# Cross-attention, rotary grouped attention and a ternary-weight gated feed-forward block

A Trainium2 kernel in Tile, and a series of changes to it. Each change is traced through the code, then its result is given.

The kernel runs a cross-attention phase over 32 `Unit` objects, a rotary self-attention phase over eight `Tile2` objects, and a gated feed-forward phase with ternary weights and quantized activations. Almost all SBUF data lives in one large tile, `arena`, cut into fixed regions by `place`, so a region is reused at different times under different names. PSUM comes from small pools with one buffer per tag: `ps_t` with `t0` and `t1`, `ps_m` with `m0` and `m1`, and a wider pool that is closed and replaced, the last time by `ps_g`, which has four buffers. Inside `tc.manual_schedule()` the order of the code is the order of issue, and queued work in `fillers` is slotted in by `fill()` so that TensorE stays busy beside the softmax steps. The framework adds every semaphore from the reads and writes it traces, so a value is right only where its write stands before its read in the code.

## The inputs

The reference program's inputs, by name, type and shape:

~~~text
x: float32 [16, 64, 1024]
ctx_4096: float32 [16, 1024, 1024]
L0_xattn_Wq: float32 [1024, 1024]
L0_xattn_Wk: float32 [1024, 256]
L0_xattn_Wv: float32 [1024, 256]
L0_xattn_Wo: float32 [1024, 1024]
L0_attn_wq: float32 [1024, 1024]
L0_attn_bq: float32 [1024]
L0_attn_wk: float32 [1024, 256]
L0_attn_bk: float32 [256]
L0_attn_wv: float32 [1024, 256]
L0_attn_bv: float32 [256]
L0_ffn_w_gate: float32 [2752, 1024]
L0_ffn_w_up: float32 [2752, 1024]
L0_ffn_w_down: float32 [1024, 2752]
L0_ffn_s_gate: float32 [1]
L0_ffn_s_up: float32 [1]
L0_ffn_s_down: float32 [1]
~~~

## The kernel

This version passes the check below. Parts that the changes do not touch are left out, as marked.

~~~python
import math
from contextlib import ExitStack
import numpy as np
import concourse.bass as bass
import concourse.tile as tile
from concourse import bass_isa, mybir
from concourse.masks import make_identity
from concourse._compat import with_exitstack
F32 = mybir.dt.float32
BF = mybir.dt.bfloat16
F8 = mybir.dt.float8e4
AF = mybir.ActivationFunctionType
ALU = mybir.AluOpType
AX = mybir.AxisListType
PSUM = bass.MemoryType.PSUM
DRAM = bass.MemoryType.DRAM
P = 128
DIM = 1024
B = 16
NQ = 64
NK = 1024
NT = B * NQ // P
KC = DIM // P
HD = 32
KVD = 256
INTER = 2752
NCH = 8
CW = INTER // NCH
NIC = (INTER + P - 1) // P
LAST = INTER - (NIC - 1) * P
NW = INTER * DIM
EPS = 1e-5
SCALE = HD ** -0.5
SQRT7 = math.sqrt(7.0)
MAGIC = 12582912.0
ARENA = 201.125
# ... lines 37 to 58 left out
):
    nc = tc.nc
    const = ctx.enter_context(tc.tile_pool(name="const", bufs=1))
    small = ctx.enter_context(tc.tile_pool(name="small", bufs=6))
    arenap = ctx.enter_context(tc.tile_pool(name="arena", bufs=1))
    ps_t = ctx.enter_context(tc.tile_pool(name="ps_t", bufs=1, space=PSUM))
    ps_m = ctx.enter_context(tc.tile_pool(name="ps_m", bufs=1, space=PSUM))
    ps_w_closed = ExitStack()
    ps_w = ps_w_closed.enter_context(tc.tile_pool(name="ps_w", bufs=1, space=PSUM))
    turns = {"t": 0, "m": 0, "four": 0}
    def t_tile(shape, dtype, name, n=None):
        turns["t"] ^= 1
        n = turns["t"] if n is None else n
        return ps_t.tile(shape, dtype, tag=f"t{n}", name=name)
    def m_tile(name):
        turns["m"] ^= 1
        return ps_m.tile([P, 512], F32, tag=f"m{turns['m']}", name=name)
    def four_tile(name):
        turns["four"] = (turns["four"] + 1) % 4
        if turns["four"] < 2:
            return ps_m.tile([P, 512], F32, tag=f"m{turns['four']}", name=name)
        return t_tile([P, 512], F32, name, turns["four"] - 2)
    def bank(n, name):
        if n == 2:
            return t_tile([P, 512], F32, name, 1)
        return ps_m.tile([P, 512], F32, tag=f"m{n}", name=name)
    arena = arenap.tile([P, int(ARENA * 256)], F32, name="arena")
    def place(kb, shape, dtype=F32):
        first, n = round(kb * 256), math.prod(shape) * mybir.dt.size(dtype)
        a = arena[:, first : first + (n + 3) // 4]
        if dtype != F32:
            a = a.bitcast(dtype)
        a = a[:, : math.prod(shape)]
        if len(shape) > 1:
            names = [f"a{i}" for i in range(len(shape))]
            sizes = dict(zip(names[1:], shape[1:]))
            a = a.rearrange(f"p ({' '.join(names)}) -> p {' '.join(names)}", **sizes)
        return a
    class Ring:
        def __init__(self, *kbs):
            self.kbs, self.n = kbs, 0
        def next(self, shape, dtype=F32):
            kb = self.kbs[self.n % len(self.kbs)]
            self.n += 1
            return place(kb, shape, dtype)
    ident = const.tile([P, P], F32, name="ident")
    make_identity(nc, ident)
    ident_b = const.tile([P, P], BF, name="ident_b")
    neg_half = const.tile([P, 1], F32, name="neg_half")
    nc.gpsimd.memset(neg_half, -0.5)
    ones = const.tile([P, HD], F32, name="ones")
    nc.vector.memset(ones, 1.0)
    pick = const.tile([P, 2, HD], F32, name="pick")
# ... lines 112 to 114 left out
    minus = const.tile([P, P], BF, name="minus")
    nc.vector.memset(minus, -1.0)
    bq_sb = const.tile([P, 8], F32, name="bq_sb")
    bk_sb = const.tile([P, 2], F32, name="bk_sb")
    asum = const.tile([P, 3, 2 * NCH], F32, name="asum")
    tot = const.tile([P, 3], F32, name="tot")
    wmean = const.tile([P, 3], F32, name="wmean")
    inverse = const.tile([P, 3], F32, name="inverse")
    magic = const.tile([P, 2], F32, name="magic")
    for i, c in enumerate((MAGIC, -MAGIC)):
        nc.vector.memset(magic[:, i : i + 1], c)
    wscale = const.tile([P, 3], F32, name="wscale")
    beta = const.tile([P, NT], F32, name="beta")
    cgate = const.tile([P, NT], F32, name="cgate")
    cup = const.tile([P, NT], F32, name="cup")
    dram = ctx.enter_context(tc.tile_pool(name="dram", bufs=1, space=DRAM))
    ternary = [
        [dram.tile([P, INTER], F8, name=f"ternary{m}_{c}") for c in range(NCH)] for m in range(2)
    ]
    ternary_d = dram.tile([NCH, P, INTER], F8, name="ternary2")
    ternary.append([ternary_d[c] for c in range(NCH)])
    spilled = [dram.tile([P, DIM], F32, name=f"spilled{t}") for t in range(NT)]
    results = [dram.tile([P, DIM], F32, name=f"results{t}") for t in range(NT - 2)]
    tops2 = [dram.tile([2, 2048], F32, name=f"tops2_{i}") for i in range(2)]
    tops = [dram.tile([1, 1024], F32, name=f"tops{i}") for i in range(2)]
# ... lines 140 to 147 left out
    def layernorm_scale(src, name):
        stats = small.tile([P, 2, 6], F32, tag="stats", name=f"st_{name}")
        for i in range(2):
            nc.vector.bn_stats(stats[:, i, :], src[:, bass.ts(i, 512)])
        mv = small.tile([P, 2], F32, tag="mv", name=f"mv_{name}")
        nc.vector.bn_aggr(mv, stats.rearrange("p a b -> p (a b)"))
        ve = small.tile([P, 1], F32, tag="ve", name=f"ve_{name}")
        nc.vector.tensor_scalar_add(ve, mv[:, 1:2], EPS)
        rstd = small.tile([P, 1], F32, tag="rstd", name=f"rs_{name}")
# ... lines 157 to 180 left out
    def load_x(dst, t):
        nc.sync.dma_start(dst, x[bass.ts(t, P), :])
    def load(src):
        st = stream.next([KC, 512])
        nc.sync.dma_start(st, src)
        return st
    def load_queries(st, src, engine, pieces):
        n = 4 // pieces
        for i in range(pieces):
            engine.dma_start(st[:, i * n : (i + 1) * n], src[:, i * n : (i + 1) * n])
        return st
    def matmul_steps(out, lhsT, rhs, done, pieces=2):
        made = []
        def piece(i):
            if i == 0:
                made.append(out())
            for k in range(i * KC // pieces, (i + 1) * KC // pieces):
                nc.tensor.matmul(
                    made[0], lhsT=lhsT(k), rhs=rhs(k), start=(k == 0), stop=(k == KC - 1)
                )
            if i == pieces - 1:
                done(made[0])
# ... lines 203 to 230 left out
    def tt_tile(name):
        return t_tile([P, 512], F32, name)
    n1T = [[place(kb + 8 * i, [4, 512]) for i in range(2)] for kb in (48, 64)]
    n1s = x1
    def transpose1(t):
        cols = bass.ts(t % 4, P)
        dst = [a[:, :, cols] for a in n1T[t // 4]]
        transposed(dst, n1s[t], f"n1p_{t}", tt_tile, ("act", "act"))
# ... lines 239 to 249 left out
    def load_context(b, h):
        ctx_halves[b, h] = load(ctxT[b, h])
# ... lines 252 to 262 left out
        def values(h, kt):
            ps = m_tile(f"v_{b}_{h}_{kt}")
            for k in range(KC):
                nc.tensor.matmul(
                    ps[:, :KVD],
                    lhsT=ctx_halves[b, h][:, k, bass.ts(kt, P)],
                    rhs=wkvs[:, k, KVD:],
                    start=(k == 0),
                    stop=(k == KC - 1),
                )
            nc.scalar.copy(v[:, h * 4 + kt, :], ps[:, :KVD])
# ... lines 274 to 285 left out
    def quarter(b, h, i):
        return ctxT[b, h, :, 4 * i : 4 * i + 4, :]
    def begin_chain(b):
        nc.sync.dma_start(chained, quarter(b, 1, 0))
    def begin_pair(b):
        nc.sync.dma_start(paired, quarter(b, 1, 0))
    def add_to_chain(b, h, i):
        nc.gpsimd.dma_start(chained, quarter(b, h, i), accum_op=ALU.add)
    def add_to_pair(b):
        nc.gpsimd.dma_start(paired, quarter(b, 0, 0), accum_op=ALU.add)
    later = []
    def project_fast(b):
# ... lines 298 to 307 left out
        whole = lambda h, i: ctx_halves[b, h][:, 4 * i : 4 * i + 4, :]
        def product(name, n, weights, what, done, first=True):
            def piece(i):
                if i == 0 and first:
                    held[n] = bank(n, f"{name}_{b}")
                for k in (2 * i, 2 * i + 1):
                    nc.tensor.matmul(
                        held[n],
                        lhsT=weights[:, k, :],
                        rhs=what()[:, k, :],
                        start=(first and k == 0),
                        stop=(k == 3),
                        skip_group_check=not first,
                    )
                if i == 1:
                    done(held[n])
            return [lambda: piece(0), lambda: piece(1)]
        def values(h, kts, n):
            def piece(i):
                if i == 0:
                    held[n] = bank(n, f"v_{b}_{h}_{kts[0]}")
                at, half = divmod(i, 2)
                for k in range(4 * half, 4 * half + 4):
                    nc.tensor.matmul(
                        held[n][:, bass.ts(at, KVD)],
                        lhsT=ctx_halves[b, h][:, k, bass.ts(kts[at], P)],
                        rhs=wkvs[:, k, KVD:],
                        start=(k == 0),
                        stop=(k == KC - 1),
                    )
                if i == 2 * len(kts) - 1:
                    nc.scalar.copy(
                        v[:, h * 4 + kts[0] : h * 4 + kts[-1] + 1, :],
                        held[n].rearrange("p (k c) -> p k c", c=KVD)[:, : len(kts)],
                    )
            return [lambda i=i: piece(i) for i in range(2 * len(kts))]
        def copy(out):
            return lambda ps: nc.scalar.copy(out, ps)
        def after_z7(ps):
            nc.vector.tensor_tensor(k21, ps, k12, ALU.subtract)
            nc.gpsimd.tensor_tensor(k22, k21, k22, ALU.subtract)
# ... lines 349 to 369 left out
    def project_first(kT, v):
        keys = [m_tile(f"k_first_{g}") for g in range(2)]
        vs = [ps_w.tile([P, 2, 2, 256], F32, tag=f"w{h}", name=f"v_first_{h}") for h in range(2)]
# ... lines 373 to 394 left out
    HALF = INTER // 2
    pieces_of_w = [(m, c) for m in range(3) for c in range(2 * NCH)]
    loaded = []
    def half_of(a, c):
        return a[:, (c % 2) * HALF : (c % 2 + 1) * HALF]
    def weight_source(m, c):
        whole = wd_flat[c // 2] if m == 2 else (wg, wu)[m][c // 2].rearrange("p k o -> p (k o)")
        return half_of(whole, c)
# ... lines 403 to 423 left out
    def thresholds():
        nc.vector.tensor_reduce(tot, asum, AX.X, ALU.add)
        nc.gpsimd.partition_all_reduce(wmean, tot, P, bass_isa.ReduceOp.add)
# ... lines 427 to 433 left out
    def in_parts(to, m):
        rest = small.tile([P, 32], F32, tag="rest")
# ... lines 436 to 440 left out
    class Unit:
        def __init__(self, n, kT, v):
            self.n, self.b, self.g, self.kT, self.v = n, n // 2, n % 2, kT, v
            self.pts = []
        def by_key(self, i):
            ws = [
                ps_w.tile([P, 2, 2, 256], F32, tag=f"w{h}", name=f"t_{self.n}_{i}_{h}")
                for h in range(2)
            ]
            for a in range(2):
                for jj in range(4):
                    rows = bass.ts(jj, HD)
                    nc.tensor.matmul(
                        ws[jj // 2][:, jj % 2, a, :],
                        lhsT=self.kT[rows, self.g, bass.ts(i * 2 + a, P)],
                        rhs=two_tiles[self.b // 2 % 2][rows, self.g, self.b % 2, :],
                        start=True,
                        stop=True,
                    )
            pt = p_ring.next([4, 2, 256])
            self.pts.append(pt)
            for turn in range(2):
                mine, other = turn, 1 - turn
                nc.scalar.copy(pt[:, 2 * mine : 2 * mine + 2], ws[mine])
                m = most[:, bass.ts(other, 512)].rearrange("p (j c) -> p j c", j=2)
                w = ws[other]
                if i == 0:
                    nc.vector.tensor_reduce(m, w.rearrange("p j a c -> p j c a"), AX.X, ALU.max)
                else:
                    for a in range(2):
                        nc.vector.tensor_tensor(m, w[:, :, a], m, ALU.max)
        def reduce(self):
            nc.vector.transpose(blocks, most)
            top = small.tile([P, HD], F32, tag="top", name=f"top_{self.n}")
# ... lines 475 to 482 left out
        def spread(self):
            row = tops[self.n % 2]
            nc.sync.dma_start(row.rearrange("o (n c) -> (o n) c", n=HD), turned_top[0:HD])
            nc.sync.dma_start(shift_by, tops[self.n % 2].to_broadcast([P, 1024]))
        def exponentials(self, i):
            pt = self.pts[i]
            by = shift_by.rearrange("p (j c) -> p j c", j=4)[:, :, None, :]
            nc.vector.tensor_tensor(pt, pt, by.to_broadcast([P, 4, 2, 256]), ALU.subtract)
            nc.scalar.activation(pt, pt, AF.Exp)
# ... lines 492 to 498 left out
        def values(self, waves):
            if waves[0] == 0:
                self.po = t_tile([P, 512], F32, f"o_{self.n}", 0)
            for i in waves:
                for a in range(2):
                    kt = i * 2 + a
                    for jj in range(4):
                        nc.tensor.matmul(
                            self.po[bass.ts(jj, HD), 0:256],
                            lhsT=self.v[:, kt, bass.ts(self.g * 4 + jj, HD)],
                            rhs=self.pts[i][:, jj, a, :],
                            start=(kt == 0),
                            stop=(kt == 7),
                        )
        def finish(self):
            for jj in range(4):
                nc.tensor.matmul(
                    self.po[bass.ts(jj, HD), 256:512],
                    lhsT=ones,
                    rhs=acc[:, jj, :],
                    start=True,
                    stop=True,
                )
# ... lines 522 to 533 left out
    def project_out(t, h):
        cols = bass.ts(h, 512)
        return matmul_steps(
            lambda: m_tile(f"wo_{t}_{h}"),
            lambda k: outputs[t][:, k // 4, k % 4, :],
            lambda k: wos[h][:, k, :],
            lambda ps: nc.vector.tensor_tensor(xs[t][:, cols], ps, xs[t][:, cols], ALU.add),
            pieces=4,
        )
    n2T = [[place(kb, [4, 512]) for kb in kbs] for kbs in ((136, 144), (48, 56))]
    n2_ring = Ring(180, 176)
    n2s = {}
    kT2 = place(112, [2, B, NQ])
# ... lines 547 to 551 left out
    turned2 = place(199, [4, HD])
    p2_ring = Ring(136, 144)
    biased_ring = Ring(172, 174)
    turned_ring = Ring(168, 170)
    rope_sb = place(192.25, [2 * NQ])
    bv_sb = place(192.75, [KVD])
    wkvs2 = place(32, [KC, 512])
    wqs2 = []
    swap = [(i + HD // 2) % HD for i in range(HD)]
    def norm2(t):
        n2s[t] = n2_ring.next([DIM])
        for step in layernorm(n2s[t], xs[t], f"n2_{t}"):
            step()
    def transpose2(t, tile):
        half, tl = t // 4, t % 4
        cols = bass.ts(tl, P)
        transposed([a[:, :, cols] for a in n2T[half]], n2s[t], f"n2p_{t}", tile, ("act", "dve"))
    def rotary(dst, ps, bias):
        split = lambda a: a.rearrange("p (b q) -> p b q", q=NQ)
        cos, sin = (
            rope_sb[:, None, i * NQ : (i + 1) * NQ].to_broadcast([P, 8, NQ]) for i in range(2)
        )
        biased, turned = biased_ring.next([512]), turned_ring.next([512])
        nc.scalar.activation(biased, ps, AF.Identity, bias=bias)
        nc.vector.stream_shuffle(turned, biased, swap)
        nc.vector.tensor_tensor(split(turned), split(turned), sin, ALU.mult)
        nc.gpsimd.tensor_tensor(split(biased), split(biased), cos, ALU.mult)
        nc.gpsimd.tensor_tensor(dst, split(biased), split(turned), ALU.add)
    def project2(half, tile):
        bs = slice(half * 8, half * 8 + 8)
        def chunk(name, dst, w, col, bias):
            return matmul_steps(
                lambda: tile(f"{name}_{half}"),
                lambda k: w(k, col),
                lambda k: n2T[half][k // 4][:, k % 4, :],
                lambda ps: rotary(dst, ps, bias),
            )
        def values(tl):
            ps = tile(f"v2_{half}_{tl}")
            for k in range(KC):
                nc.tensor.matmul(
                    ps[:, :KVD],
                    lhsT=n2T[half][k // 4][:, k % 4, bass.ts(tl, P)],
                    rhs=wkvs2[:, k, KVD:],
                    start=(k == 0),
                    stop=(k == KC - 1),
                )
            nc.vector.tensor_tensor(v2[:, half * 4 + tl, :], ps[:, :KVD], bv_sb, ALU.add)
        steps = []
        kv_weight = lambda k, g: wkvs2[:, k, bass.ts(g, P)]
        for g in range(2):
            steps += chunk(f"k2_{g}", kT2[:, g, bs, :], kv_weight, g, bk_sb[:, g : g + 1])
        steps += [lambda tl=tl: values(tl) for tl in range(4)]
        for g in range(2):
            for r in range(4):
                n = g * 4 + r
                steps += chunk(
                    f"q2_{n}",
                    queries[g][:, bs, r, :],
# ... lines 611 to 613 left out
                )
        return steps
    class Tile2:
        def __init__(self, t, w):
            self.t, self.w = t, w
        def by_key(self):
            t = self.t
            s = self.w.rearrange("p j (g c) -> p j g c", g=2)
            for g in range(2):
                for b2 in range(2):
                    for jj in range(4):
                        rows = bass.ts(jj, HD)
                        b = 2 * t + b2
                        nc.tensor.matmul(
                            s[bass.ts(b2, NQ), jj, g, :],
                            lhsT=kT2[rows, g, b, :],
                            rhs=qa[g][rows, bass.ts(b, 256)],
                            start=True,
                            stop=True,
                        )
            self.p = p2_ring.next([4, 2, 256])
            self.flat = self.p.rearrange("p j g c -> p (j g c)")
            for i in range(2):
                nc.scalar.copy(
                    self.flat[:, bass.ts(i, 1024)],
                    self.w[:, 2 * i : 2 * i + 2].rearrange("p j c -> p (j c)"),
                )
            self.top = small.tile([P, 2 * HD], F32, tag="top2", name=f"top2_{t}")
        def maxima(self, i):
            cols = bass.ts(i, 1024)
            nc.vector.transpose(blocks2[:, cols], self.flat[:, cols])
            nc.vector.tensor_reduce(
                self.top[:, bass.ts(i, HD)],
                blocks2[:, cols].rearrange("p (b k) -> p b k", k=HD),
                AX.X,
                ALU.max,
            )
        def row(self):
            for q in range(4):
                for i in range(2):
                    nc.vector.transpose(
                        quarters2[0:HD, q // 2 * 2 + i, q % 2, :],
                        self.top[bass.ts(q, HD), bass.ts(i, HD)],
                    )
            nc.vector.tensor_reduce(
                turned2[0:HD], quarters2[0:HD].rearrange("p n q c -> p n c q"), AX.X, ALU.max
            )
            rows = tops2[self.t % 2]
            nc.sync.dma_start(
                rows.rearrange("b (i p c) -> p (b i) c", i=2, c=HD), turned2[0:HD]
            )
            for b2 in range(2):
                nc.sync.dma_start(
                    shift2[bass.ts(b2, NQ)], rows[b2 : b2 + 1].to_broadcast([NQ, 2048])
                )
        def subtract(self):
            nc.vector.tensor_tensor(self.flat, self.flat, shift2, ALU.subtract)
        def exponentials(self):
            nc.scalar.activation(self.flat, self.flat, AF.Exp, scale=SCALE)
        def values(self):
            t, p, w = self.t, self.p, self.w
            for g in range(2):
                for jj in range(4):
                    for b2 in range(2):
                        rows = bass.ts(b2, NQ)
                        nc.tensor.matmul(
                            w[bass.ts(jj, HD), b2, bass.ts(g, 256)],
                            lhsT=v2[rows, t, bass.ts(g * 4 + jj, HD)],
                            rhs=p[rows, jj, g, :],
                            start=True,
                            stop=True,
                        )
            for g in range(2):
                for jj in range(4):
                    for b2 in range(2):
                        rows = bass.ts(b2, NQ)
                        nc.tensor.matmul(
                            w[bass.ts(jj, HD), 2 + b2, 0:256],
                            lhsT=pick[rows, g, :],
                            rhs=p[rows, jj, g, :],
                            start=(g == 0),
                            stop=(g == 1),
                        )
            for b2 in range(2):
                nc.scalar.copy(
                    oS[:, :, :, b2, :], w[:, b2].rearrange("p (g r q) -> p g r q", g=2, q=NQ)
                )
            nc.scalar.copy(
                sS.rearrange("p r b q -> p b r q"),
                w[:, 2:4, 0:256].rearrange("p b (r q) -> p b r q", q=NQ),
            )
        def finish(self):
            t, w = self.t, self.w
            flat = lambda a: a.rearrange("p b q -> p (b q)")
            for r in range(4):
                nc.tensor.transpose(w[:, 2, bass.ts(r, P)], flat(sS[:, r]), ident)
            for g in range(2):
                for r in range(4):
                    nc.tensor.transpose(w[:, g, bass.ts(r, P)], flat(oS[:, g, r]), ident)
            rt = small.tile([P, 4, 4, 2], F32, tag="rt", name=f"rt_{t}")
            nc.vector.reciprocal(
                rt, w[:, 2].rearrange("p (r j c) -> p r j c", r=4, j=4)[:, :, :, 0:2]
            )
            done = oS.rearrange("p g r b q -> p g (r b q)")
            for g in range(2):
                nc.vector.tensor_tensor(
                    done[:, g].rearrange("p (j r d) -> p r j d", j=4, r=4),
                    w[:, g].rearrange("p (r j d) -> p r j d", r=4, j=4),
                    rt[:, :, :, g : g + 1].to_broadcast([P, 4, 4, HD]),
                    ALU.mult,
                )
            nc.gpsimd.tensor_tensor(xs[t], xs[t], done.rearrange("p g c -> p (g c)"), ALU.add)
    xn3_at, xq_at = 180, 166
    xqT = [
        place(kb, [KC, P], BF)
        for kb in (176, 178, 193.75, 195.75, 168.5, 170.5, 93.9375, 28)
    ]
    inter = [
        place(kb, [INTER]) for kb in (48, 58.75, 69.5, 80.25, 0, 10.75, 136, 146.75)
    ]
    wb_ring = Ring(32, 34.6875, 37.375, 40.0625, 91.25, 42.75)
    relu_ring = Ring(45.4375, 192.25)
    prod_ring = Ring(172.5, 174)
    wds = [place(112 + c if c < 16 else 6 + c, [DIM], F8) for c in range(NIC)]
    q_ring = Ring(157.5, 162.875)
    qT_ring = Ring(48, 59)
    xq3 = {}
    wbs = {}
    def quantize(t):
        xn = place(xn3_at, [DIM])
        statistics, normalize = layernorm(xn, xs[t], f"n3_{t}")
        b = beta[:, t : t + 1]
        rb = small.tile([P, 1], F32, tag="rb", name=f"rb_{t}")
        def magnitude():
            normalize()
            nc.vector.tensor_reduce(b, xn, AX.X, ALU.add, apply_absolute_value=True)
        def scaled():
            nc.vector.tensor_scalar_mul(b, b, 1.0 / DIM)
            nc.vector.tensor_scalar_add(rb, b, EPS)
            nc.vector.reciprocal(rb, rb)
            nc.vector.tensor_scalar(xn, xn, SQRT7, rb, ALU.mult, ALU.mult)
        def rounded():
            nc.vector.tensor_scalar(xn, xn, -8.0, 7.0, ALU.max, ALU.min)
            xq3[t] = place(xq_at, [DIM], BF)
            nc.vector.tensor_scalar(xq3[t], xn, MAGIC, MAGIC, ALU.add, ALU.subtract)
            nc.gpsimd.tensor_tensor(cgate[:, t : t + 1], b, wscale[:, 0:1], ALU.mult)
            nc.gpsimd.tensor_tensor(cup[:, t : t + 1], b, wscale[:, 1:2], ALU.mult)
        return [statistics, magnitude, scaled, rounded]
    def transpose3(t):
        tp = t_tile([P, KC, P], BF, f"xqp_{t}")
        for k in range(KC):
            nc.tensor.transpose(tp[:, k, :], xq3[t][:, bass.ts(k, P)], ident_b)
        nc.scalar.copy(xqT[t], tp)
    def fetch(n):
        wbs[n] = []
        for i in range(2):
            q = wb_ring.next([KC, CW], F8)
            nc.sync.dma_start(q.rearrange("p k o -> p (k o)"), ternary[i][n % NCH])
            wbs[n].append(q)
    def gate_up(n, t, banks):
        c = n % NCH
        relu, prod = relu_ring.next([CW]), prod_ring.next([CW])
        for i in range(2):
            ps = banks(i)
            for k in range(KC):
                nc.tensor.matmul(
                    ps[:, :CW],
                    lhsT=xqT[t][:, k, :],
                    rhs=wbs[n][i][:, k, :],
                    start=(k == 0),
                    stop=(k == KC - 1),
                )
            if i == 0:
                nc.scalar.activation(relu, ps[:, :CW], AF.Relu, scale=cgate[:, t : t + 1])
        nc.vector.scalar_tensor_tensor(
            prod, ps[:, :CW], cup[:, t : t + 1], relu, ALU.mult, ALU.mult
        )
        nc.gpsimd.tensor_tensor(inter[t][:, bass.ts(c, CW)], prod, relu, ALU.mult)
    cos_down, q8, qTs = {}, {}, {}
    def quantize8(t):
        gamma = small.tile([P, 1], F32, tag="gamma", name=f"gamma_{t}")
        rg = small.tile([P, 1], F32, tag="rg", name=f"rg_{t}")
        def magnitude():
            nc.vector.tensor_reduce(gamma, inter[t], AX.X, ALU.max, apply_absolute_value=True)
            nc.vector.tensor_scalar_add(rg, gamma, EPS)
            nc.vector.reciprocal(rg, rg)
        def scale():
            nc.vector.tensor_scalar(inter[t], inter[t], 127.0, rg, ALU.mult, ALU.mult)
        def rounded():
            q8[t] = q_ring.next([INTER], BF)
            nc.vector.tensor_scalar(q8[t], inter[t], MAGIC, MAGIC, ALU.add, ALU.subtract)
            co = small.tile([P, 1], F32, tag="co", name=f"co_{t}")
            nc.vector.tensor_scalar(co, gamma, 1.0 / 127.0, wscale[:, 2:3], ALU.mult, ALU.mult)
            cos_down[t] = co
        return [magnitude, scale, rounded]
    def fetch_down():
        wd_rows = ternary_d.rearrange("c p f -> (c p f)").rearrange("(i h) -> i h", h=DIM)
        nc.gpsimd.memset(wds[NIC - 1][LAST:], 0.0)
        for c0, c1 in ((0, 16), (16, NIC - 1)):
            nc.sync.dma_start(
                place(112 if c0 == 0 else 22, [c1 - c0, DIM], F8),
                wd_rows[c0 * P : c1 * P].rearrange("(c p) h -> p c h", p=P),
            )
        nc.sync.dma_start(wds[NIC - 1][:LAST], wd_rows[(NIC - 1) * P :])
    def transpose8(t):
        def piece(c0):
            if c0 == 0:
                qTs[t] = qT_ring.next([NIC, P], BF)
                nc.gpsimd.memset(qTs[t][LAST:, NIC - 1, :], 0.0)
            q, qT = q8[t], qTs[t]
            n = min(8, NIC - c0)
            tp = t_tile([P, 8, P], BF, f"qp_{t}_{c0}")
            full = n if c0 + n < NIC else n - 1
            for c in range(full):
                nc.tensor.transpose(tp[:, c, :], q[:, bass.ts(c0 + c, P)], ident_b)
            if full < n:
                nc.tensor.transpose(tp[:LAST, full, :], q[:, (NIC - 1) * P :], ident_b)
            nc.scalar.copy(qT[:, c0 : c0 + full, :], tp[:, :full, :])
            if full < n:
                nc.scalar.copy(qT[:LAST, NIC - 1, :], tp[:LAST, full, :])
        return [lambda c0=c0: piece(c0) for c0 in range(0, NIC, 8)]
    def down(t, h, inside=None):
        cols = bass.ts(h, 512)
        ps = m_tile(f"d_{t}_{h}")
        for c in range(NIC):
            nc.tensor.matmul(
                ps,
                lhsT=qTs[t][:, c, :],
                rhs=wds[c][:, cols],
# ... lines 843 to 847 left out
        nc.vector.scalar_tensor_tensor(
            xs[t][:, cols], ps, cos_down[t], xs[t][:, cols], ALU.mult, ALU.add
        )
        nc.sync.dma_start(out[bass.ts(t, P), cols], xs[t][:, cols])
    fillers = []
    def fill(n=1):
        for _ in range(n):
            if fillers:
                fillers.pop(0)()
    with tc.manual_schedule():
# ... lines 858 to 867 left out
        for t in range(NT // 2):
            key_steps[1][t]()
            transpose1(t)
        unit, last = Unit(0, kT, v), None
        for half in range(2):
            for g in range(2):
                for r in range(4):
# ... lines 875 to 881 left out
                    if half == 1 and g == 1 and r == 2:
                        unit.reduce()
            for t in (2, 3) if half == 0 else ():
                nc.sync.dma_start(spilled[t], place(4 * t, [DIM]))
        unit.spread()
        load_context(1, 0)
        for t in range(4, NT):
            nc.sync.dma_start(spilled[t], place(4 * t, [DIM]))
        fillers += value_steps[1]
        tiles = [(kT, v)]
        for n in range(2 * B):
            b = n // 2
            if n % 2 == 0:
                fill(len(fillers))
                if b == 0:
                    load_context(1, 1)
# ... lines 898 to 901 left out
                elif b + 1 < B:
                    kT, v, steps = project_fast(b + 1)
                    fillers += steps
                if b + 1 < B:
                    tiles.append((kT, v))
                else:
                    for t in range(4):
                        load_x(xs[t], t)
# ... lines 910 to 912 left out
                    for t in (0, 1):
                        for h in range(2):
                            fillers += project_out(t, h)
            following = Unit(n + 1, *tiles[(n + 1) // 2]) if n + 1 < 2 * B else None
            for i in range(4):
                if following:
# ... lines 919 to 927 left out
                if i == 1 and n == 2 * B - 2:
                    nc.sync.dma_start(wkvs2, wkv2)
                fast, odd = 1 <= b < B - 1, n % 2
                if not odd and fast:
                    if i == 2:
                        load_context(b + 1, 1)
# ... lines 934 to 942 left out
                if n % 4 == 0 and 0 <= t < NT - 2:
                    if i == 2:
                        nc.sync.dma_start(results[t], place(4 * (t % 2), [DIM]))
                    if i == 3:
                        nc.sync.dma_start(place(4 * (t % 2), [DIM]), spilled[t + 2])
                if n == 2 * B - 3 and i == 2:
                    for t in (4, 5, 0, 1, 2, 3):
                        nc.sync.dma_start(outputs[t].rearrange("p g r c -> p (g r c)"), results[t])
                fill(2)
                if i == 0 and not odd and fast:
                    add_to_chain(b + 1, 0, 0)
                if i < 3 and (n < 8 or i % 2 == 0 and (n, i) != (8, 0) or odd and i == 1):
                    treat_piece()
                held_back = not odd and fast
                if i in (1, 2) and following:
                    unit.exponentials(2 * i - 2)
                    if i == 1 or not held_back:
                        unit.sums(2 * i - 2)
                if i == 1 and not odd and fast:
                    add_to_pair(b + 1)
                if i == 1 and not following:
                    unit.exponentials(1)
                    unit.sums(1)
                fill(1 if i == 0 and fast else 2)
                if n < 8 and i == 0:
                    treat_piece()
# ... lines 969 to 972 left out
                if i == 1 and odd and b + 2 < B:
                    add_to_chain(b + 2, 1, 1)
                if last and i == 0:
                    last.values((2, 3))
                    last.finish()
                if i == 0 and not following:
                    unit.exponentials(0)
                    unit.sums(0)
                if i in (1, 2) and following:
                    unit.exponentials(2 * i - 1)
                    if i == 2 or not held_back:
                        unit.sums(2 * i - 1)
                while later:
                    later.pop(0)()
                if last and i == 1:
                    last.quotients()
                if i == 1 and not following:
                    for e in (2, 3):
                        unit.exponentials(e)
                        unit.sums(e)
                if i == 2:
                    unit.values((0, 1))
                if i == 3 and not following:
                    unit.values((2, 3))
            if n == 2 * B - 4:
# ... lines 998 to 1001 left out
            if n == 2 * B - 2:
                for t in (6, 7):
                    load_x(xs[t], t)
            last, unit = unit, following
        fill(len(fillers))
        for t in (2, 3):
            for h in range(2):
                fillers += project_out(t, h)
                if t == 2:
                    fillers += [lambda h=h: norm2(h)]
            fillers += [lambda t=t: (transpose2(t - 2, m_tile), norm2(t))]
        fill(9)
        last.finish()
        last.quotients()
        fill(len(fillers))
        for h in range(2):
            fillers += project_out(6, h)
        fillers += [lambda: transpose2(2, m_tile)]
        for h in range(2):
            fillers += project_out(7, h)
        fill(len(fillers))
        transpose2(3, m_tile)
        nc.sync.dma_start(rope_sb, rope)
        nc.sync.dma_start(bv_sb, bv.to_broadcast([P, KVD]))
        for g in range(2):
            wqs2.append(load_queries(stream.next([4, KC, P]), wq2[g], nc.sync, 1))
        for n, step in enumerate(project2(0, m_tile)):
            step()
            if n % 2 == 1 and n < 8:
                norm2(4 + n // 2)
            if n % 2 == 1 and 2 < n < 10:
                transpose2(4 + n // 2 - 1, tt_tile)
        fillers += project2(1, four_tile)
        ps_w_closed.close()
        ps_w2 = ps_w_closed.enter_context(tc.tile_pool(name="ps_w2", bufs=1, space=PSUM))
        w = ps_w2.tile([P, 4, 512], F32, name="w2")
        fill(2)
        two, last = None, None
        for t in range(NT + 1):
            two, last = (Tile2(t, w) if t < NT else None), two
            late = t >= NT // 2
            if t == NT // 2 - 2:
                for n in range(2):
                    fetch(n)
            if t == NT // 2:
                fill(len(fillers))
                fetch(2)
                steps = [(n, tt) for n in range(NCH) for tt in range(NT // 2)]
                steps[:12] = [s for s in steps[:12] if s[1] < 3] + [(n, 3) for n in range(3)]
                def beside(n, tt):
                    gate_up(n, tt, lambda i: four_tile(f"gu_{n}_{tt}_{i}"))
                    if tt == NT // 2 - 1:
                        fetch(n + 3)
                fillers += [lambda s=s: beside(*s) for s in steps]
            if t > 1:
                transpose3(t - 2)
            if t == NT // 2:
                fill(2)
            pieces = quantize(t - 1) if last and two else []
            def piece():
                if pieces:
                    pieces.pop(0)()
            if two:
                two.by_key()
            if last:
                last.subtract()
            fill()
            if last:
                last.exponentials()
            if two:
                two.maxima(0)
            fill()
            if last:
                last.values()
            if two:
                two.maxima(1)
            fill()
            if last:
                last.finish()
            if two:
                two.row()
            for n in range(4):
                if n == 3 and not late and two:
                    break
                fill()
                piece()
            while pieces:
                piece()
        fill(len(fillers))
        pieces = quantize(NT - 1)
        pieces[0]()
        pieces[2:] = [lambda two=pieces[2:]: [piece() for piece in two]]
        steps = [(n, t) for n in range(NCH, 2 * NCH) for t in range(NT // 2, NT)]
        steps[:12] = [s for s in steps[:12] if s[1] < NT - 1] + [s for s in steps[:12] if s[1] == NT - 1]
        beside = {9 + 2 * i: step for i, step in enumerate(sum(map(quantize8, range(4)), []))}
        beside[0] = lambda: (pieces[1](), fetch_down())
        beside[2] = pieces[2]
        beside[6] = lambda: transpose3(NT - 1)
        for t in range(2):
            for i, step in enumerate(transpose8(t)):
                beside[14 + 8 * t + 2 * i] = step
            beside[20 + 8 * t] = lambda t=t: (down(t, 0), down(t, 1))
        more = None
        for i, (n, t) in enumerate(steps):
            if i == 2:
                ps_w_closed.close()
                more = ctx.enter_context(tc.tile_pool(name="ps_g", bufs=4, space=PSUM))
            if more:
                gate_up(n, t, lambda j: more.tile([P, 512], F32, tag="g", name=f"g_{n}_{t}_{j}"))
            else:
                gate_up(n, t, lambda j: m_tile(f"gu_{n}_{t}_{j}"))
            if i in beside:
                beside[i]()
            if t == NT - 1 and n + 3 < 2 * NCH:
                fetch(n + 3)
        for step in transpose8(2):
            step()
        for t in range(2, NT):
            if t + 2 < NT:
                for step in quantize8(t + 2):
                    step()
            down(t, 0)
            following = transpose8(t + 1) if t + 1 < NT else []
            for step in following[:2]:
                step()
            down(t, 1, following[2] if following else None)
def _rope_constants():
    inv = np.float32(1.0) / np.float32(10000.0) ** (
        np.arange(0, HD, 2, dtype=np.float32) / np.float32(HD)
    )
    ang = np.arange(NQ, dtype=np.float32)[:, None] * inv.astype(np.float32)[None, :]
    rows = np.arange(P) % (HD // 2)
    sign = np.where(np.arange(P) % HD < HD // 2, -1.0, 1.0).astype(np.float32)
    cos, sin = np.cos(ang).astype(np.float32), np.sin(ang).astype(np.float32)
    return np.concatenate([cos.T[rows], sin.T[rows] * sign[:, None]], axis=1)
def _query_weights(w):
    return w.reshape(KC, P, 2, 4, 4, HD).transpose(2, 1, 4, 0, 3, 5).reshape(2, P, 4, KC, P)
def _kv_weights(wk, wv):
    return np.concatenate([wk, wv], axis=1).reshape(KC, P, 512).transpose(1, 0, 2)
def _up_weights(w):
    return w.reshape(NCH, CW, KC, P).transpose(0, 3, 2, 1)
def kernel(**inputs):
    import concourse.bacc as bacc
    from concourse.bass_utils import run_bass_kernel_spmd
    a = {k: np.asarray(v) for k, v in inputs.items()}
    arrays = {
        "x": a["x"].reshape(B * NQ, DIM),
        "ctxT": a["ctx_4096"].reshape(B, 2, 512, KC, P).transpose(0, 1, 4, 3, 2),
        "wq": _query_weights(a["L0_xattn_Wq"]),
        "wkv": _kv_weights(a["L0_xattn_Wk"], a["L0_xattn_Wv"]),
# ... lines 1152 to 1168 left out
    arrays = {f"in_{k}": np.ascontiguousarray(v) for k, v in arrays.items()}
    nc = bacc.Bacc("TRN2", target_bir_lowering=False, num_devices=1)
    args = [
        nc.dram_tensor(k, v.shape, mybir.dt.from_np(v.dtype), kind="ExternalInput").ap()
        for k, v in arrays.items()
    ]
    args.append(nc.dram_tensor("out_0", (B * NQ, DIM), F32, kind="ExternalOutput").ap())
# ... lines 1176 to 1180 left out
~~~

## The check

Each version is built for the chip and then run in the instruction-level simulator with its race detector on. The run must end, and the outputs must be finite and agree with the reference within bounds. A version can fail by a data race (a PSUM bank conflict among them), a semaphore race, a deadlock, NaN or inf, wrong values, a read of memory that it has not written, or a refusal by the build. The simulator fills memory that was never written with NaN and refuses most reads of bytes that still belong to an earlier tile. Tile gives a tile its slot at its first write; tiles of one tag take their slots in the order in which the code first writes them, while other ready work may be reordered; a deadlock over slots is found when the kernel is built.

## Change 1, to the kernel above

~~~diff
--- before.py
+++ after.py
@@ -1047,14 +1047,14 @@
                 fill(len(fillers))
                 fetch(2)
                 steps = [(n, tt) for n in range(NCH) for tt in range(NT // 2)]
-                steps[:12] = [s for s in steps[:12] if s[1] < 3] + [(n, 3) for n in range(3)]
+                steps[:12] = [
+                    (n, tt) for tiles in ((0, 1), (2,), (3,)) for n in range(3) for tt in tiles
+                ]
                 def beside(n, tt):
                     gate_up(n, tt, lambda i: four_tile(f"gu_{n}_{tt}_{i}"))
                     if tt == NT // 2 - 1:
                         fetch(n + 3)
                 fillers += [lambda s=s: beside(*s) for s in steps]
-            if t > 1:
-                transpose3(t - 2)
             if t == NT // 2:
                 fill(2)
             pieces = quantize(t - 1) if last and two else []
@@ -1071,6 +1071,8 @@
             if two:
                 two.maxima(0)
             fill()
+            if t > 1:
+                transpose3(t - 2)
             if last:
                 last.values()
             if two:
@@ -1089,14 +1091,13 @@
                 piece()
         fill(len(fillers))
         pieces = quantize(NT - 1)
-        pieces[0]()
-        pieces[2:] = [lambda two=pieces[2:]: [piece() for piece in two]]
         steps = [(n, t) for n in range(NCH, 2 * NCH) for t in range(NT // 2, NT)]
         steps[:12] = [s for s in steps[:12] if s[1] < NT - 1] + [s for s in steps[:12] if s[1] == NT - 1]
         beside = {9 + 2 * i: step for i, step in enumerate(sum(map(quantize8, range(4)), []))}
-        beside[0] = lambda: (pieces[1](), fetch_down())
-        beside[2] = pieces[2]
-        beside[6] = lambda: transpose3(NT - 1)
+        beside[0] = fetch_down
+        for i, piece in enumerate(pieces):
+            beside[(1, 2, 4, 5)[i]] = piece
+        beside[8] = lambda: transpose3(NT - 1)
         for t in range(2):
             for i, step in enumerate(transpose8(t)):
                 beside[14 + 8 * t + 2 * i] = step
@@ -1109,7 +1110,7 @@
             if more:
                 gate_up(n, t, lambda j: more.tile([P, 512], F32, tag="g", name=f"g_{n}_{t}_{j}"))
             else:
-                gate_up(n, t, lambda j: m_tile(f"gu_{n}_{t}_{j}"))
+                gate_up(n, t, lambda j: four_tile(f"gu_{n}_{t}_{j}"))
             if i in beside:
                 beside[i]()
             if t == NT - 1 and n + 3 < 2 * NCH:
~~~

The change moves `transpose3(t - 2)` after `maxima(0)` and a `fill()`, reorders the first twelve gate-up steps by tile, and respreads the last `quantize` pieces over later steps. Two things are to be checked: whether `transpose3` has written each `xqT[t]` before the first `gate_up` that reads it, and whether `transpose3(NT - 1)` falls between `rounded` and the first `gate_up` on that tile.

The first twelve steps are now six on tiles 0 and 1, three on tile 2 and three on tile 3. At `t == 4` `fill(2)` takes (0,0) and (0,1), and the next two fills take (1,0) and (1,1). `transpose3(2)` follows. The fill after `two.maxima(1)` takes (2,0), and since `late` is true the `range(4)` loop runs four times: (2,1), (0,2), (1,2), (2,2). That is nine steps, with tile 2 written in time.

At `t == 5` the fill after `last.subtract()` takes the tenth step, (0,3). Its matmuls load `lhsT=xqT[t][:, k, :]` from the region at 195.75. `transpose3(3)` fills that region only after the second fill, which takes (1,3). Being first in the code, the reads do not wait for that copy. Bytes that are not tile 3's activations enter the array as bf16 weights, and those with an all-ones exponent are NaN or inf.

For the last tile, `rounded` sits at `beside[5]`, the transpose at `beside[8]` and (8,7) at step 9, so that place holds. The stale weights decide.

Verdict: it produces NaN or inf.

Result: the version produced NaN or inf.

~~~text
NonfiniteError: the PE array's copy of I-8276's weights has 3034 nan elements, 18.51806640625%
~~~

## Change 2, to the kernel above

~~~diff
--- before.py
+++ after.py
@@ -732,7 +732,7 @@
         place(kb, [INTER]) for kb in (48, 58.75, 69.5, 80.25, 0, 10.75, 136, 146.75)
     ]
     wb_ring = Ring(32, 34.6875, 37.375, 40.0625, 91.25, 42.75)
-    relu_ring = Ring(45.4375, 192.25)
+    relu_ring = Ring(45.4375, 192.25, 199.625)
     prod_ring = Ring(172.5, 174)
     wds = [place(112 + c if c < 16 else 6 + c, [DIM], F8) for c in range(NIC)]
     q_ring = Ring(157.5, 162.875)
@@ -756,21 +756,22 @@
             nc.vector.tensor_scalar(xn, xn, -8.0, 7.0, ALU.max, ALU.min)
             xq3[t] = place(xq_at, [DIM], BF)
             nc.vector.tensor_scalar(xq3[t], xn, MAGIC, MAGIC, ALU.add, ALU.subtract)
-            nc.gpsimd.tensor_tensor(cgate[:, t : t + 1], b, wscale[:, 0:1], ALU.mult)
-            nc.gpsimd.tensor_tensor(cup[:, t : t + 1], b, wscale[:, 1:2], ALU.mult)
         return [statistics, magnitude, scaled, rounded]
     def transpose3(t):
         tp = t_tile([P, KC, P], BF, f"xqp_{t}")
         for k in range(KC):
             nc.tensor.transpose(tp[:, k, :], xq3[t][:, bass.ts(k, P)], ident_b)
         nc.scalar.copy(xqT[t], tp)
+        nc.gpsimd.tensor_tensor(cgate[:, t : t + 1], beta[:, t : t + 1], wscale[:, 0:1], ALU.mult)
+        nc.gpsimd.tensor_tensor(cup[:, t : t + 1], beta[:, t : t + 1], wscale[:, 1:2], ALU.mult)
     def fetch(n):
         wbs[n] = []
         for i in range(2):
             q = wb_ring.next([KC, CW], F8)
-            nc.sync.dma_start(q.rearrange("p k o -> p (k o)"), ternary[i][n % NCH])
+            queue = nc.sync if n < 3 else nc.gpsimd
+            queue.dma_start(q.rearrange("p k o -> p (k o)"), ternary[i][n % NCH])
             wbs[n].append(q)
-    def gate_up(n, t, banks):
+    def gate_up(n, t, banks, scalar=False):
         c = n % NCH
         relu, prod = relu_ring.next([CW]), prod_ring.next([CW])
         for i in range(2):
@@ -785,6 +786,11 @@
                 )
             if i == 0:
                 nc.scalar.activation(relu, ps[:, :CW], AF.Relu, scale=cgate[:, t : t + 1])
+        if scalar:
+            nc.scalar.activation(prod, ps[:, :CW], AF.Copy, scale=cup[:, t : t + 1])
+            nc.scalar.activation(relu, relu, AF.Square)
+            nc.gpsimd.tensor_tensor(inter[t][:, bass.ts(c, CW)], prod, relu, ALU.mult)
+            return
         nc.vector.scalar_tensor_tensor(
             prod, ps[:, :CW], cup[:, t : t + 1], relu, ALU.mult, ALU.mult
         )
@@ -1047,41 +1053,44 @@
                 fill(len(fillers))
                 fetch(2)
                 steps = [(n, tt) for n in range(NCH) for tt in range(NT // 2)]
-                steps[:12] = [s for s in steps[:12] if s[1] < 3] + [(n, 3) for n in range(3)]
+                steps[:12] = [
+                    (n, tt) for tiles in ((0, 1), (2,), (3,)) for n in range(3) for tt in tiles
+                ]
                 def beside(n, tt):
-                    gate_up(n, tt, lambda i: four_tile(f"gu_{n}_{tt}_{i}"))
+                    gate_up(n, tt, lambda i: four_tile(f"gu_{n}_{tt}_{i}"), scalar=True)
                     if tt == NT // 2 - 1:
                         fetch(n + 3)
                 fillers += [lambda s=s: beside(*s) for s in steps]
-            if t > 1:
-                transpose3(t - 2)
-            if t == NT // 2:
-                fill(2)
             pieces = quantize(t - 1) if last and two else []
             def piece():
                 if pieces:
                     pieces.pop(0)()
+            if t == NT // 2:
+                last.exponentials()
+                fill(2)
             if two:
                 two.by_key()
-            if last:
-                last.subtract()
+                two.maxima(0)
+                two.maxima(1)
+                two.row()
             fill()
-            if last:
+            if last and t != NT // 2:
                 last.exponentials()
-            if two:
-                two.maxima(0)
-            fill()
+                fill()
+            if t == NT // 2 + 1:
+                transpose3(t - 2)
             if last:
                 last.values()
-            if two:
-                two.maxima(1)
             fill()
             if last:
                 last.finish()
-            if two:
-                two.row()
-            for n in range(4):
-                if n == 3 and not late and two:
+            fill()
+            if t > 1 and t != NT // 2 + 1:
+                transpose3(t - 2)
+            for n in range(3):
+                if n == 2 and two:
+                    two.subtract()
+                if n == 2 and two and t <= NT // 2:
                     break
                 fill()
                 piece()
@@ -1089,14 +1098,13 @@
                 piece()
         fill(len(fillers))
         pieces = quantize(NT - 1)
-        pieces[0]()
-        pieces[2:] = [lambda two=pieces[2:]: [piece() for piece in two]]
         steps = [(n, t) for n in range(NCH, 2 * NCH) for t in range(NT // 2, NT)]
         steps[:12] = [s for s in steps[:12] if s[1] < NT - 1] + [s for s in steps[:12] if s[1] == NT - 1]
         beside = {9 + 2 * i: step for i, step in enumerate(sum(map(quantize8, range(4)), []))}
-        beside[0] = lambda: (pieces[1](), fetch_down())
-        beside[2] = pieces[2]
-        beside[6] = lambda: transpose3(NT - 1)
+        beside[0] = fetch_down
+        for i, piece in enumerate(pieces):
+            beside[(1, 2, 4, 5)[i]] = piece
+        beside[7] = lambda: transpose3(NT - 1)
         for t in range(2):
             for i, step in enumerate(transpose8(t)):
                 beside[14 + 8 * t + 2 * i] = step
@@ -1109,7 +1117,7 @@
             if more:
                 gate_up(n, t, lambda j: more.tile([P, 512], F32, tag="g", name=f"g_{n}_{t}_{j}"))
             else:
-                gate_up(n, t, lambda j: m_tile(f"gu_{n}_{t}_{j}"))
+                gate_up(n, t, lambda j: four_tile(f"gu_{n}_{t}_{j}"))
             if i in beside:
                 beside[i]()
             if t == NT - 1 and n + 3 < 2 * NCH:
~~~

The change moves `cgate` and `cup` into `transpose3`, adds a ScalarE path to `gate_up`, and reorders the attention and gate-up loop around `two.subtract`. Two things are to be checked: whether `transpose3` has written a tile's `xqT`, `cgate` and `cup` before `gate_up` reads them, and whether `subtract` uses its own tile's `shift2` before that tile's `exponentials`.

At `t == 4` five steps, all on tiles 0 and 1, precede `transpose3(2)`. At `t == 5` (1,2) and (2,2) precede `transpose3(3)`, and (0,3) follows it with `cgate` and `cup` written. `two.row()` loads `shift2`, `two.subtract()` reads it in the same iteration, and `exponentials` comes in the next. Both places hold.

The bank of `transpose3` remains. `project2(1, four_tile)` queues 24 steps, two per chunk. Before `transpose3(0)` the fills number 2, then 5, 6 and 4: 17. Step 17 is the first half of the `q2` chunk with n = 4, the eleventh `four_tile` call from 0, so it holds `t1`, with `bufs=1`.

`t_tile` flips `turns["t"]` at each call. On 1, `transpose3(0)` waits for `t1`; its release needs the read in `rotary`, which needs matmuls k = 4 to 7, queued behind these transposes. TensorE runs matmuls in program order (the Trainium skill's page on TensorE), so the circle closes. On 0, `transpose3(1)` would meet chunk n = 7 half done in `t0` after step 23. Neither parity escapes.

Verdict: it deadlocks.

Result: the version deadlocked.

~~~text
DeadlockException: Deadlock detected!
Tile xqp_0_7743 (needed by I-7744, InstMatmult from kernel.py::763) is waiting for a slot of tag 't1' of pool 'ps_t' (bufs=1); all of that tag's slots are held by q2_4_1_7738.
If the tiles on a line above must be live at the same time, raise bufs= for their tag or give some of them another tag.
  line 1184, in kernel: with tile.TileContext(nc) as tc:
~~~

## Change 3, to the kernel above

~~~diff
--- before.py
+++ after.py
@@ -1047,14 +1047,14 @@
                 fill(len(fillers))
                 fetch(2)
                 steps = [(n, tt) for n in range(NCH) for tt in range(NT // 2)]
-                steps[:12] = [s for s in steps[:12] if s[1] < 3] + [(n, 3) for n in range(3)]
+                steps[:12] = [
+                    (n, tt) for tiles in ((0, 1), (2,), (3,)) for n in range(3) for tt in tiles
+                ]
                 def beside(n, tt):
                     gate_up(n, tt, lambda i: four_tile(f"gu_{n}_{tt}_{i}"))
                     if tt == NT // 2 - 1:
                         fetch(n + 3)
                 fillers += [lambda s=s: beside(*s) for s in steps]
-            if t > 1:
-                transpose3(t - 2)
             if t == NT // 2:
                 fill(2)
             pieces = quantize(t - 1) if last and two else []
@@ -1071,6 +1071,8 @@
             if two:
                 two.maxima(0)
             fill()
+            if t > 1 and t != NT // 2 + 1:
+                transpose3(t - 2)
             if last:
                 last.values()
             if two:
@@ -1081,7 +1083,7 @@
             if two:
                 two.row()
             for n in range(4):
-                if n == 3 and not late and two:
+                if n == 3 and two and t <= NT // 2:
                     break
                 fill()
                 piece()
@@ -1089,14 +1091,13 @@
                 piece()
         fill(len(fillers))
         pieces = quantize(NT - 1)
-        pieces[0]()
-        pieces[2:] = [lambda two=pieces[2:]: [piece() for piece in two]]
         steps = [(n, t) for n in range(NCH, 2 * NCH) for t in range(NT // 2, NT)]
         steps[:12] = [s for s in steps[:12] if s[1] < NT - 1] + [s for s in steps[:12] if s[1] == NT - 1]
         beside = {9 + 2 * i: step for i, step in enumerate(sum(map(quantize8, range(4)), []))}
-        beside[0] = lambda: (pieces[1](), fetch_down())
-        beside[2] = pieces[2]
-        beside[6] = lambda: transpose3(NT - 1)
+        beside[0] = fetch_down
+        for i, piece in enumerate(pieces):
+            beside[(1, 2, 4, 5)[i]] = piece
+        beside[8] = lambda: transpose3(NT - 1)
         for t in range(2):
             for i, step in enumerate(transpose8(t)):
                 beside[14 + 8 * t + 2 * i] = step
@@ -1109,7 +1110,7 @@
             if more:
                 gate_up(n, t, lambda j: more.tile([P, 512], F32, tag="g", name=f"g_{n}_{t}_{j}"))
             else:
-                gate_up(n, t, lambda j: m_tile(f"gu_{n}_{t}_{j}"))
+                gate_up(n, t, lambda j: four_tile(f"gu_{n}_{t}_{j}"))
             if i in beside:
                 beside[i]()
             if t == NT - 1 and n + 3 < 2 * NCH:
~~~

The change moves the `transpose3(t - 2)` call later under a new condition on `t`, reorders the first gate-up steps by tile, alters a `fill` limit, and respreads the last `quantize` pieces. Two things are to be checked: whether `transpose3(NT - 1)` comes after `rounded` and before `gate_up` uses that tile, and whether every other `xqT[t]` is written by `transpose3` before `gate_up` reads it.

The pieces of `quantize(NT - 1)` sit at `beside[1]`, `[2]`, `[4]` and `[5]`, the last being `rounded`. `beside[8]` holds `transpose3(NT - 1)`. The reordered list puts nine steps on tiles 4 to 6 first, so (8,7) is step 9. The last tile is rounded, transposed and then read, in that order.

For the other tiles the loop calls `transpose3(t - 2)` under `if t > 1 and t != NT // 2 + 1:`. With `NT` 8, `t` takes 2, 3, 4, 6, 7 and 8, which gives tiles 0, 1, 2, 4, 5 and 6. The excluded `t == 5` is the one that would transpose tile 3, so `xqT[3]` at 195.75 never receives its activations.

At `t == 4` eight steps run: two, two, one, then three before the `break`. At `t == 5` the first fill takes (2,2) and the second takes (0,3), whose matmuls load `xqT[3]` as weights. Foreign arena bytes read as bf16 include NaN patterns, and the product is not finite.

Verdict: it produces NaN or inf.

Result: the version produced NaN or inf.

~~~text
NonfiniteError: the PE array's copy of I-8279's weights has 3034 nan elements, 18.51806640625%
~~~

## Change 4, to the kernel above

~~~diff
--- before.py
+++ after.py
@@ -1053,9 +1053,6 @@
                     if tt == NT // 2 - 1:
                         fetch(n + 3)
                 fillers += [lambda s=s: beside(*s) for s in steps]
-            if t > 1:
-                transpose3(t - 2)
-            if t == NT // 2:
                 fill(2)
             pieces = quantize(t - 1) if last and two else []
             def piece():
@@ -1071,6 +1068,8 @@
             if two:
                 two.maxima(0)
             fill()
+            if t > 1:
+                transpose3(t - 2)
             if last:
                 last.values()
             if two:
~~~

The change moves `transpose3(t - 2)` after `maxima(0)` and a `fill()`, and places `fill(2)` in the block that queues the gate-up steps. Two things are to be checked: whether `transpose3(t - 2)` reads the shared `xq3` place before `quantize(t - 1)` overwrites it, and whether each `xqT[t]` is written before the first queued `gate_up` that reads it.

`xq3[t]` is one region, `place(xq_at, [DIM], BF)`, shared by all tiles. In iteration `t`, `transpose3(t - 2)` now stands before `last.values()`. The pieces of `quantize(t - 1)`, whose last one rewrites that region, run in the `for n in range(4)` loop and the `while pieces` after `last.finish()`. The transposes read before the overwrite, so the first place holds.

The queued list keeps its order: (0,0), (0,1), (0,2), (1,0) and so on. At `t == 4` the `fill(2)` inside the block takes (0,0) and (0,1); their tiles were transposed at `t == 2` and `t == 3`. The fill after `last.subtract()` takes the third step, (0,2).

That step's matmuls read `lhsT=xqT[t][:, k, :]` for tile 2, the region at 193.75. Its writer, `transpose3(2)`, stands one further fill later in the same iteration. The read is first in the code, so nothing makes it wait for the copy. TensorE loads bytes of an earlier use as bf16 weights, and those with an all-ones exponent are NaN or inf.

Verdict: it produces NaN or inf.

Result: the version produced NaN or inf.

~~~text
NonfiniteError: the PE array's copy of I-8010's weights has 38 nan elements, 0.23193359375%
~~~

## Change 5, to the kernel above

~~~diff
--- before.py
+++ after.py
@@ -732,7 +732,7 @@
         place(kb, [INTER]) for kb in (48, 58.75, 69.5, 80.25, 0, 10.75, 136, 146.75)
     ]
     wb_ring = Ring(32, 34.6875, 37.375, 40.0625, 91.25, 42.75)
-    relu_ring = Ring(45.4375, 192.25)
+    relu_ring = Ring(45.4375, 192.25, 199.625)
     prod_ring = Ring(172.5, 174)
     wds = [place(112 + c if c < 16 else 6 + c, [DIM], F8) for c in range(NIC)]
     q_ring = Ring(157.5, 162.875)
@@ -758,7 +758,7 @@
             nc.vector.tensor_scalar(xq3[t], xn, MAGIC, MAGIC, ALU.add, ALU.subtract)
             nc.gpsimd.tensor_tensor(cgate[:, t : t + 1], b, wscale[:, 0:1], ALU.mult)
             nc.gpsimd.tensor_tensor(cup[:, t : t + 1], b, wscale[:, 1:2], ALU.mult)
-        return [statistics, magnitude, scaled, rounded]
+        return [statistics, magnitude, rounded]
     def transpose3(t):
         tp = t_tile([P, KC, P], BF, f"xqp_{t}")
         for k in range(KC):
@@ -768,9 +768,10 @@
         wbs[n] = []
         for i in range(2):
             q = wb_ring.next([KC, CW], F8)
-            nc.sync.dma_start(q.rearrange("p k o -> p (k o)"), ternary[i][n % NCH])
+            queue = nc.sync if n < 3 else nc.gpsimd
+            queue.dma_start(q.rearrange("p k o -> p (k o)"), ternary[i][n % NCH])
             wbs[n].append(q)
-    def gate_up(n, t, banks):
+    def gate_up(n, t, banks, scalar=False):
         c = n % NCH
         relu, prod = relu_ring.next([CW]), prod_ring.next([CW])
         for i in range(2):
@@ -785,6 +786,11 @@
                 )
             if i == 0:
                 nc.scalar.activation(relu, ps[:, :CW], AF.Relu, scale=cgate[:, t : t + 1])
+        if scalar:
+            nc.scalar.activation(prod, ps[:, :CW], AF.Copy, scale=cup[:, t : t + 1])
+            nc.scalar.activation(relu, relu, AF.Square)
+            nc.gpsimd.tensor_tensor(inter[t][:, bass.ts(c, CW)], prod, relu, ALU.mult)
+            return
         nc.vector.scalar_tensor_tensor(
             prod, ps[:, :CW], cup[:, t : t + 1], relu, ALU.mult, ALU.mult
         )
@@ -1047,41 +1053,44 @@
                 fill(len(fillers))
                 fetch(2)
                 steps = [(n, tt) for n in range(NCH) for tt in range(NT // 2)]
-                steps[:12] = [s for s in steps[:12] if s[1] < 3] + [(n, 3) for n in range(3)]
+                steps[:12] = [
+                    (n, tt) for tiles in ((0, 1), (2,), (3,)) for n in range(3) for tt in tiles
+                ]
                 def beside(n, tt):
-                    gate_up(n, tt, lambda i: four_tile(f"gu_{n}_{tt}_{i}"))
+                    gate_up(n, tt, lambda i: four_tile(f"gu_{n}_{tt}_{i}"), scalar=True)
                     if tt == NT // 2 - 1:
                         fetch(n + 3)
                 fillers += [lambda s=s: beside(*s) for s in steps]
-            if t > 1:
-                transpose3(t - 2)
-            if t == NT // 2:
-                fill(2)
             pieces = quantize(t - 1) if last and two else []
             def piece():
                 if pieces:
                     pieces.pop(0)()
+            if t == NT // 2:
+                last.exponentials()
+                fill(2)
             if two:
                 two.by_key()
-            if last:
-                last.subtract()
+                two.maxima(0)
+                two.maxima(1)
+                two.row()
             fill()
-            if last:
+            if last and t != NT // 2:
                 last.exponentials()
-            if two:
-                two.maxima(0)
-            fill()
+                fill()
+            if t == NT // 2 + 1:
+                transpose3(t - 2)
             if last:
                 last.values()
-            if two:
-                two.maxima(1)
             fill()
             if last:
                 last.finish()
-            if two:
-                two.row()
-            for n in range(4):
-                if n == 3 and not late and two:
+            fill()
+            if t > 1 and t != NT // 2 + 1:
+                transpose3(t - 2)
+            for n in range(3):
+                if n == 2 and two:
+                    two.subtract()
+                if n == 2 and two and t <= NT // 2:
                     break
                 fill()
                 piece()
@@ -1089,14 +1098,13 @@
                 piece()
         fill(len(fillers))
         pieces = quantize(NT - 1)
-        pieces[0]()
-        pieces[2:] = [lambda two=pieces[2:]: [piece() for piece in two]]
         steps = [(n, t) for n in range(NCH, 2 * NCH) for t in range(NT // 2, NT)]
         steps[:12] = [s for s in steps[:12] if s[1] < NT - 1] + [s for s in steps[:12] if s[1] == NT - 1]
         beside = {9 + 2 * i: step for i, step in enumerate(sum(map(quantize8, range(4)), []))}
-        beside[0] = lambda: (pieces[1](), fetch_down())
-        beside[2] = pieces[2]
-        beside[6] = lambda: transpose3(NT - 1)
+        beside[0] = fetch_down
+        for i, piece in enumerate(pieces):
+            beside[(1, 2, 4, 5)[i]] = piece
+        beside[7] = lambda: transpose3(NT - 1)
         for t in range(2):
             for i, step in enumerate(transpose8(t)):
                 beside[14 + 8 * t + 2 * i] = step
@@ -1109,7 +1117,7 @@
             if more:
                 gate_up(n, t, lambda j: more.tile([P, 512], F32, tag="g", name=f"g_{n}_{t}_{j}"))
             else:
-                gate_up(n, t, lambda j: m_tile(f"gu_{n}_{t}_{j}"))
+                gate_up(n, t, lambda j: four_tile(f"gu_{n}_{t}_{j}"))
             if i in beside:
                 beside[i]()
             if t == NT - 1 and n + 3 < 2 * NCH:
~~~

The change alters the list of pieces `quantize` returns, adds a ScalarE path to `gate_up`, moves some fetches to `nc.gpsimd`, and reorders the attention and gate-up loop. Two things are to be checked: whether `xn` and `beta` hold their scaled values when `rounded` reads them, and whether `transpose3` has written each `xqT[t]` before `gate_up` reads it.

`scaled` multiplies `b` by `1.0 / DIM`, forms `rb` and scales `xn`; the returned list now omits it. `rounded` would clamp an unscaled `xn`, and `cgate` and `cup` would carry a sum over 1024 instead of a mean. Those values are wrong, but only in a run. The transposes of tiles 2 and 3 precede (0,2) and (0,3), so the second place holds.

The build meets the bank of `transpose3(0)` first. Two fills precede the loop, `t == 0` adds 5, `t == 1` adds 6 and `t == 2` adds 4 before the call: 17. Of the 24 steps of `project2(1, four_tile)`, number 17 opens the `q2` chunk with n = 4, which `four_tile` puts on `t1`, one slot.

Where `turns["t"]` flips to 1, the transpose needs `t1`; the chunk frees it after `rotary` reads it; that read needs step 18's matmuls; they stand behind the transpose, and TensorE runs matmuls in program order. Where it flips to 0, `transpose3(1)` lands on `t0` beside chunk n = 7, opened by step 23. Either way the slots deadlock.

Verdict: it deadlocks.

Result: the version deadlocked.

~~~text
DeadlockException: Deadlock detected!
Tile xqp_0_7741 (needed by I-7742, InstMatmult from kernel.py::765) is waiting for a slot of tag 't1' of pool 'ps_t' (bufs=1); all of that tag's slots are held by q2_4_1_7736.
If the tiles on a line above must be live at the same time, raise bufs= for their tag or give some of them another tag.
  line 1184, in kernel: with tile.TileContext(nc) as tc:
~~~
